# A change to a kernel

A Trainium2 kernel in raw Bass. Each change is traced through the code before it is run; then its result is given, and at the end why.

## The inputs

From the reference program:

~~~python
kernel_name = 'mk_perceiver_d2_seqx_r8_ce5e40'
~~~

The reference program's inputs, by name, type and shape:

~~~text
x: float32 [8, 64, 256]
ctx_2048: float32 [8, 128, 256]
L0_xattn_Wq: float32 [256, 256]
L0_xattn_bq: float32 [256]
L0_xattn_Wkv: float32 [256, 512]
L0_xattn_bkv: float32 [512]
L0_xattn_Wp: float32 [256, 256]
L0_xattn_bp: float32 [256]
L0_attn_Wq: float32 [256, 2048]
L0_attn_Wk: float32 [256, 2048]
L0_attn_Wv: float32 [256, 2048]
L0_attn_Wo: float32 [2048, 256]
L0_attn_lambda_init: float32 [16]
L0_ffn_w_gate: float32 [256, 8]
L0_ffn_w_gate_up: float32 [8, 256, 256]
L0_ffn_w_down: float32 [8, 128, 256]
L0_ffn_w_sh_gate_up: float32 [256, 1024]
L0_ffn_w_sh_down: float32 [512, 256]
L1_xattn_q_w: float32 [256, 2048]
L1_xattn_q_b: float32 [2048]
L1_xattn_k_w: float32 [256, 2048]
L1_xattn_k_b: float32 [2048]
L1_xattn_v_w: float32 [256, 2048]
L1_xattn_v_b: float32 [2048]
L1_xattn_ki_w: float32 [256, 2048]
L1_xattn_ki_b: float32 [2048]
L1_xattn_vi_w: float32 [256, 2048]
L1_xattn_vi_b: float32 [2048]
L1_xattn_o_w: float32 [2048, 256]
L1_xattn_o_b: float32 [256]
L1_xattn_nq_s: float32 [2048]
L1_xattn_nkt_s: float32 [2048]
L1_xattn_nki_s: float32 [2048]
L1_attn_W_latent: float32 [256, 128]
L1_attn_b_latent: float32 [128]
L1_attn_W_d: float32 [256, 2048]
L1_attn_b_d: float32 [2048]
L1_attn_W_proj: float32 [2048, 256]
L1_attn_b_proj: float32 [256]
L1_ffn_Wg: float32 [8, 256]
L1_ffn_w1: float32 [8, 704, 256]
L1_ffn_w3: float32 [8, 704, 256]
L1_ffn_w2: float32 [8, 256, 704]
~~~

## The kernel

This version passes the check below. Parts that the changes do not touch are left out, as marked.

~~~python
from contextlib import ExitStack
import numpy as np
import concourse.bass as bass
from concourse import mybir
ALU = mybir.AluOpType
ACT = mybir.ActivationFunctionType
AX = mybir.AxisListType
# ... lines 8 to 13 stand in the diff
P = 128
D = 256
C2 = D // P
B, T = 8, 64
NT = B * T // P
NTOK = B * T
S = 128
NKT = B
H = 16
HD0 = 16
HW = 64
# ... lines 25 to 28 left out
CHUNKS = 6
WIDE = CHUNKS * P
TILES, SLOTS, RAWS, GATHERS = 15, 16, 4, 4
# ... lines 32 to 34 left out
LN255 = float(np.log(255.0))
RING = 4
# ... lines 37 to 57 left out
def build(nc, x_in, ctx_in, w_x0, w_l0a, w_l0f, w_l1p, w_l1x, w_l1a, w_l1f, gates, vecs, rows, ident_in, mask_in, rope_in, rotm_in, wl_in, out):
    with ExitStack() as top:
        def sem(name):
            return top.enter_context(nc.semaphore(name))
        def sb(name, shape, dt=F32, ctx=top):
            return ctx.enter_context(nc.sbuf_tensor(name, shape, dt))
        ps = top.enter_context(nc.psum_tensor("ps", [P, 8, 512], F32))
        x = sb("x", [P, NT, D])
        xn = sb("xn", [P, NT, D])
# ... lines 67 to 83 left out
        gate = sb("gate", [P, 2, C2, 8])
# ... lines 85 to 101 left out
        ctx = sb("ctx", [P, NKT, D])
        below = sb("below", [P, P], BF16)
        ones_bf = sb("ones_bf", [P, P], BF16)
        before = sb("before", [P, NT, 8], BF16)
# ... lines 106 to 111 left out
        rms = sb("rms", [P, NKT + NT])
# ... lines 113 to 118 left out
        pti = sb("pti", [P, RING, B * S], I16, mp)
# ... lines 120 to 140 left out
        x0 = {n: sem("x0_" + n) for n in (
            "wx_hi", "filled", "mm", "ke", "ve", "dve", "q2", "vr", "vq", "qrep", "kint", "kd", "k1", "kres", "k2", "krep", "idbf", "vti", "vi_t", "vi", "pta",
            "turn", "qkt", "s", "nm", "nb", "e", "pt", "pv", "rs", "out", "y", "at_t", "at_hi", "at_lo")}
        turned_in = [sem("x0_turned_in_%d" % r) for r in range(RING)]
        wv_loaded, wv_hi, wv_lo = sem("wv_loaded"), sem("wv_hi"), sem("wv_lo")
        l0 = {n: sem("l0_" + n) for n in ("lam", "q", "v", "qe", "ke", "ve", "s", "se", "dve", "sh", "e", "d", "t", "te", "pv", "ohi", "olo")}
        ff = {n: sem("ff_" + n) for n in ("lg", "dve", "shift", "e", "comb", "gates", "g", "sg", "h", "hhi", "hlo", "ev")}
        l1 = {n: sem("l1_" + n) for n in ("set", "sqq", "kst", "qst", "sqk", "acck", "accq", "accp", "ms", "var", "placed", "s", "se", "dve", "sh", "e", "p", "t", "te", "u", "uhi", "ulo", "ohi", "olo")}
        la = {n: sem("la_" + n) for n in ("wl", "tab", "kd", "km", "lt", "lte", "dve", "q", "qm", "qe", "s", "sh", "e", "p", "t", "te", "pv", "ohi", "olo")}
        again = {
# ... lines 151 to 157 stand in the diff
        gather_landed = [sem("gather_landed_%d" % r) for r in range(GATHERS)]
        added = sem("added")
        sums_set, xn_stored, WV = wv_hi, wv_lo, H // VG
        def mo_at(name, n):
            return again[name][1] + n
        x_ready = sem("x_ready")
        y_done = sem("y_done")
        stored = sem("stored")
        def mm3(o, a, b, start, stop, **kw):
            nc.tensor.matmul(o, a[0], b[0], start=start, stop=False, **kw)
# ... lines 168 to 187 left out
        def load_block(sp, n, k, m, src, stage, skip=0, first=False):
# ... lines 189 to 194 left out
            block_of = src[bass.ds(m, 1)].rearrange("a p m -> p (a m)")
# ... lines 196 to 199 left out
        def load_first(sp, src, stage, skip=0):
# ... lines 201 to 249 left out
        def hi_part(act, part, i, k, stage, stride=2):
# ... lines 251 to 257 left out
            for src, split in by_parity(part, stage, raw[:, u, cols], dst[:, u, 0:cols.stop - cols.start]):
                last = nc.scalar.activation(split, src, ACT.Copy)
# ... lines 260 to 300 left out
        def ln_dve_norm(dve, n):
            for k in range(2):
                dve.wait_ge(ln_pow, 2 * n + k + 1)
                for t in half(k):
                    last = nc.vector.tensor_scalar(xn[:, t, :], x[:, t, :], mv[:, t, 0:1], rstd[:, t:t + 1], ALU.subtract, ALU.mult)
# ... lines 306 to 323 left out
        def busy(pe, bank, count):
            for _ in range(count):
                nc.tensor.matmul(ps[:, bank, :], ident_bf[:], ident_bf[:].unsqueeze(1).broadcast_to([P, 4, P]), start=True, stop=True)
        def ln_pe(pe, n, base=0, idle=None):
            for t in range(NT):
# ... lines 329 to 332 left out
                for c in range(C2):
                    last = nc.tensor.transpose(ps[:, base + t // 2, ((t % 2) * C2 + c) * P:((t % 2) * C2 + c + 1) * P], xn[:, t, c * P:(c + 1) * P], ident[:])
# ... lines 335 to 338 left out
        def ln_act(act, n, base=0):
            for j in range(2):
                bank, hi, _ = ln_views(j, base)
                act.wait_ge(ln_t, 2 * n + j + 1)
                nc.scalar.activation(hi, bank, ACT.Copy).then_inc(ln_hi, 1)
        def twice_of(part, off):
            return part[:, off:off + D].unsqueeze(1).broadcast_to([1, 2, D])
        def twice(off):
            return row[:, off:off + D].unsqueeze(1).broadcast_to([1, 2, D])
        def y_start(off):
            src = twice(off) if off is not None else zero[:, :].broadcast_to([1, 512])
# ... lines 350 to 365 left out
                dve.wait_ge(x_ready, 2 * n + k + 1)
                ln_dve_stats(dve, n + 1, k)
        def flat(ap):
            return ap.rearrange("p a b -> p (a b)")
        mc = ExitStack()
        ct_hi = sb("ct_hi", [P, C2, B * S], F32R, mc)
        ct_lo = sb("ct_lo", [P, C2, B * S], F32R, mc)
        acc = sb("acc", [P, 2048], ctx=mc)
        m0 = ExitStack()
        wx = sb("wx", [P, C2, 1024], ctx=m0)
        wx_hi = sb("wx_hi", [P, C2, 1024], F32R, m0)
# ... lines 377 to 383 stand in the diff
        ks = sb("ks", [P, NKT * H], ctx=m0)
        kr = sb("kr", [P, NKT * H], ctx=m0)
        vs = sb("vs", [P, C2], ctx=m0)
        vr = sb("vr", [P, C2], ctx=m0)
# ... lines 388 to 394 stand in the diff
        nm = sb("nm", [P, 3], ctx=m0)
        nb = sb("nb", [P, 3], ctx=m0)
        sums = sb("sums", [P, 2, 8], ctx=m0)
        rs = sb("rs", [P, 8], ctx=m0)
        m0.close()
        m1 = ExitStack()
        qh = sb("qh", [P, 512], ctx=m1)
        kh = sb("kh", [P, 512], ctx=m1)
        dd = sb("dd", [P, 2, 256], ctx=m1)
        ddt = sb("ddt", [P, 2, P], ctx=m1)
# ... lines 405 to 420 left out
        h_hi = sb("h_hi", [P, 2, 512], F32R, m2)
        h_lo = sb("h_lo", [P, 2, 512], F32R, m2)
# ... lines 423 to 425 left out
        kst = sb("kst", [P, H, B * S], ctx=m3)
# ... lines 427 to 429 left out
        rk = flat(xn[:, 2:4, :]).rearrange("p (g k) -> p g k", g=4)
# ... lines 431 to 446 left out
        masks = sb("masks", [P, 2, SLOTS], ctx=m5)
        first_at = sb("first_at", [P, NT, P], ctx=m5)
        last_id = sb("last_id", [P, 2], ctx=m5)
        last_at = sb("last_at", [P, 2, NT, P], F32R, m5)
# ... lines 451 to 480 left out
        dw_hi = sb("dw_hi", [P, 2, CHUNKS, D], F32R, m5)
        dw_lo = sb("dw_lo", [P, 2, CHUNKS, D], F32R, m5)
# ... lines 483 to 492 left out
        def setup_sync(sp):
# ... lines 494 to 504 left out
            for dst, src in ((vec, vecs), (mask, mask_in), (rope, rope_in), (gate, gates), (rotm, rotm_in), (wl, wl_in)):
                sp.dma_start(dst[:], src).then_inc(consts, 16)
        CONSTS = 6 * 16
        def clear_idle(eng, buf, signal):
            heads = buf[:, :, 0:H * HW].rearrange("p t (h w) -> p t h w", w=HW)
            eng.memset(heads[:, :, :, 3 * HD0:HW], 0.0).then_inc(signal, 1)
            eng.memset(buf[:, :, H * HW:(H + 2) * HW], 0.0).then_inc(signal, 1)
        def setup_pool(pool):
# ... lines 513 to 518 left out
            nc.gpsimd.tensor_tensor(row_lo, row[:, 0:2 * D], row_hi.bitcast(F32), ALU.subtract).then_inc(row_lo_done, 1)
        def by_head(ap, t):
            return ap[:, t:t + 4, :].rearrange("p t (h e) -> p t h e", e=HD0)
        def slot_of(ap, r, t):
            return ap[:, t:t + 4, 0:H * HW].rearrange("p t (h w) -> p t h w", w=HW)[:, :, :, r * HD0:(r + 1) * HD0]
        def head_bits(ap, t):
            return ap[:, t:t + 4, :].bitcast(BF16).rearrange("p t (h e w) -> p t h e w", e=HD0, w=2)[:, :, :, :, 1]
        row_hi, row_lo, row_one = wa_hi[0:1, 0, 0:2 * D], wa_lo[0:1, 0, 0:2 * D], wa_hi[0:1, 1, 0:P]
# ... lines 527 to 531 left out
        def l0x_pe_before(pe):
# ... lines 533 to 541 left out
            def bias_rows(bank, off):
                for k in range(2):
                    nc.tensor.matmul(ps[:, bank + k, :], row_one, twice_of(row_hi, off), start=True, stop=False, skip_group_check=True)
# ... lines 545 to 597 left out
        def l0x_turn_values(pe, c):
            pe.wait_ge(x0["vti"], 2 * (c + 1))
            pe.wait_ge(x0["qkt"], (3, 6)[c])
            for k in range(NKT):
                last = nc.tensor.transpose(bank_bf(1)[:, k * P:(k + 1) * P], vti[:, c, k * P:(k + 1) * P], ident_bf[:])
            last.then_inc(x0["vi_t"], 1)
        PART = 8
        def turn_bank(pair, part):
            return bank_bf(0 if pair == 0 and part else 1)
        def l0x_turn(pe, pair, part):
            if pair and part:
                pe.wait_ge(x0["qkt"], 2 * pair + part)
            if pair == 1:
                pe.wait_ge(x0["qkt"], 2)
            if (pair, part) in ((1, 1), (3, 0)):
                pe.wait_ge(x0["vi"], pair // 2 + 1)
            cols = slice(pair * 2 * HW, (pair + 1) * 2 * HW)
            tiles = [q_rep[:, t, cols] for t in range(NT)] + [k_rep[:, t, cols] for t in range(NKT)]
# ... lines 616 to 625 stand in the diff
            k, a, t, pair, u = n % 8, (n % 8) // 4, n % 4, n // 8, (n // 8) % 2
            if n < UNITS:
                if k == 0 and n:
                    pe.wait_ge(x0["qkt"], 2 * pair + 2)
                if n == 2:
                    pe.wait_ge(x0["ve"], 2)
                if n >= 3:
                    pe.wait_ge(x0["e"], n - 2)
                for j in range(2):
                    if n == 0:
                        pe.wait_ge(x0["qkt"], j + 1)
                    last = nc.tensor.matmul(slot(n)[:, j * 512:(j + 1) * 512], qkt[64 * a:64 * a + 48, u, t * P:(t + 1) * P],
# ... lines 638 to 654 stand in the diff
                l0x_turn(pe, pair + 1, TURN.index(k))
        def l0x_turn_out(pe, c):
            for t in range(NT):
                last = nc.tensor.transpose(ps[:, 1 + c, t * P:(t + 1) * P], xn[:, t, c * P:(c + 1) * P], ident[:])
            last.then_inc(x0["at_t"], 1)
        def l0x_out(pe, c, tiles):
            pe.wait_ge(x0["at_lo"], c + 1)
            for t in tiles:
                last = y_tile(t, xt(c, t * P, P), (wx_hi[:, c, 3 * D:], wx_lo[:, c, 3 * D:]), False, c == 1)
            if c == 1:
                last.then_inc(x0["y"], 1)
        def l0x_pe(pe):
            l0x_pe_before(pe)
            for n in range(UNITS + VL):
                l0x_pe_unit(pe, n)
                if n in VI_TURN:
                    l0x_turn_values(pe, VI_TURN.index(n))
                if n == UNITS:
                    pe.wait_ge(x0["qkt"], H)
                    pe.wait_ge(x0["out"], H // 4)
                    l0x_turn_out(pe, 0)
                if n == UNITS + 1:
                    pe.wait_ge(consts, CONSTS)
                    pe.wait_ge(x0["e"], UNITS - 1)
# ... lines 679 to 683 left out
                if n == UNITS + 2:
                    l0x_out(pe, 0, half(0))
            l0x_out(pe, 0, half(1))
            pe.wait_ge(x0["out"], H // 2)
            l0x_turn_out(pe, 1)
            busy(pe, 5, 3)
            l0x_out(pe, 1, range(NT))
        def l0x_pool(pool):
            wx_low(pool, 2, 2)
        def wx_low(pool, k, n):
            pool.wait_ge(x0["wx_hi"], n)
# ... lines 695 to 706 stand in the diff
                if n >= 3:
                    pool.wait_ge(x0["e"], n - 2)
                nc.gpsimd.tensor_scalar(nb[:, b:b + 1], nm[:, b:b + 1], qs[:, col:col + 1], LN255, ALU.mult, ALU.add).then_inc(x0["nb"], 1)
# ... lines 710 to 718 stand in the diff
                    wx_low(pool, 3, 3)
# ... lines 720 to 736 stand in the diff
            nc.scalar.activation(row_one, ones[0:1, :], ACT.Copy).then_inc(row_hi_done, 1)
            nc.scalar.activation(row_hi, row[:, 0:2 * D], ACT.Copy).then_inc(row_hi_done, 1)
            act.wait_ge(wk_loaded, 16)
            nc.scalar.activation(wx_hi[:, :, D:2 * D], wx[:, :, D:2 * D], ACT.Copy).then_inc(x0["wx_hi"], 1)
            def weights_hi(k):
                nc.scalar.activation(wx_hi[:, :, k * D:(k + 1) * D], wx[:, :, k * D:(k + 1) * D], ACT.Copy).then_inc(x0["wx_hi"], 1)
            for h in range(2):
                act.wait_ge(ct_t, h + 1)
                nc.scalar.activation(ct_hi[:, :, 512 * h:512 * (h + 1)], ps[:, CT_BANK[h]:CT_BANK[h] + 2, :], ACT.Copy).then_inc(ct_hi_done, 1)
            act.wait_ge(wx_loaded, 16)
            weights_hi(2)
            for j in range(2):
                bank = ln_views(j, CT_BANK[0])[0]
                act.wait_ge(ln_t, j + 1)
                nc.scalar.activation(xt_full[:, :, 2 * j * P:2 * (j + 1) * P].rearrange("p c (t n) -> p t c n", n=P), bank, ACT.Copy).then_inc(ln_hi, 1)
            weights_hi(3)
            nc.scalar.activation(out_one, ones[0:1, :], ACT.Copy).then_inc(row_hi_done, 1)
            nc.scalar.activation(out_hi, row[:, R_BP:R_BP + D], ACT.Copy).then_inc(row_hi_done, 1)
            act.wait_ge(consts, CONSTS)
            act.wait_ge(set_up, SET_UP)
            def rounded(j):
                act.wait_ge(x0["ke"], j + 1)
                nc.scalar.activation(kf[:, 4 * j:4 * j + 4, :], kf[:, 4 * j:4 * j + 4, :], ACT.Identity, bias=rnd[:, 0:1]).then_inc(x0["kint"], 1)
            def values(c):
                act.wait_ge(x0["mm"], 4 + c)
                nc.scalar.activation(vf[:, c, :], flat(ps[:, V_BANK[c]:V_BANK[c] + 2, :]), ACT.Identity, bias=vec[:, XVB + c:XVB + c + 1]).then_inc(x0["ve"], 1)
            def key_part(r, j):
                ready, src, done = (x0["kd"], kf, x0["k1"]) if r == 0 else (x0["kres"], kres, x0["k2"])
                act.wait_ge(ready, j + 1)
                nc.scalar.activation(slot_of(k_rep, r, 4 * j), head_bits(src, 4 * j), ACT.Copy).then_inc(done, 1)
# ... lines 767 to 772 left out
            for r in range(1, 3):
                nc.scalar.activation(slot_of(q_rep, r, 0), slot_of(q_rep, 0, 0), ACT.Copy).then_inc(x0["qrep"], 1)
            key_part(1, 0)
            key_part(1, 1)
            for part in range(2):
                cols = slice(PART * P * part, min(PART * P * (part + 1), NTOK + B * S))
                act.wait_ge(x0["turn"], part + 1)
                nc.scalar.activation(qkt[:, 0, cols], turn_bank(0, part)[:, 0:cols.stop - cols.start], ACT.Copy).then_inc(x0["qkt"], 1)
            values(1)
            act.wait_ge(x0["vr"], 1)
            nc.scalar.activation(vf[:, 0, :], vf[:, 0, :], ACT.Identity, bias=rnd[:, 0:1], scale=vr[:, 0:1]).then_inc(x0["vq"], 1)
            def unit(n):
                k, pair, u = n % 8, n // 8, (n // 8) % 2
                act.wait_ge(x0["nb"], n + 1)
                if n >= RING:
                    act.wait_ge(turned_in[n % RING], (n // RING) * 16)
                if k == 0 and n >= 16:
                    act.wait_ge(x0["out"], pair - 1)
                col = 2 * pair + (n % 4) * H + k // 4
                nc.scalar.activation(ei[:, n % RING, :], slot(n), ACT.Exp, bias=nb[:, n % 3:n % 3 + 1],
                                     scale=qs[:, col:col + 1], accum_out=sums[:, u, k:k + 1]).then_inc(x0["e"], 1)
            for n in range(UNITS):
                unit(n)
            for c in range(C2):
                act.wait_ge(x0["at_t"], c + 1)
                nc.scalar.activation(xt_hi[:, c, :], ps[:, 1 + c, :], ACT.Copy, scale=vs[:, c:c + 1]).then_inc(x0["at_hi"], 1)
# ... lines 799 to 808 stand in the diff
            c = Count(0)
            step = x0["dve"]
            nc.vector.memset(vti[:, 0, 0:2 * P], 0.5).then_inc(x0["filled"], 1)
            clear_idle(nc.vector, k_rep, x0["idbf"])
            dve.wait_ge(ident_loaded, 16)
            nc.vector.tensor_copy(ident_bf[:], ident[:]).then_inc(x0["idbf"], 1)
            dve.wait_ge(set_up, SET_UP)
            for k in range(2):
                dve.wait_ge(x_loaded[k], 16)
                ln_dve_stats(dve, 0, k)
            ln_dve_norm(dve, 0)
# ... lines 820 to 835 left out
            def heads(ap, j):
                return ap[:, 4 * j:4 * j + 4, :].rearrange("p t (h e) -> p (t h) e", e=HD0)
            def in_bank(k):
                return ps[:, k:k + 2, :].rearrange("p b (u e) -> p (b u) e", e=HD0)
            def of_half(ap, j):
                return ap[:, 4 * H * j:4 * H * (j + 1)]
            def per_head(ap, j):
                return of_half(ap, j).unsqueeze(2).broadcast_to([P, 4 * H, HD0])
# ... lines 844 to 868 left out
            nc.vector.scalar_tensor_tensor(heads(qf, 0), in_bank(Q_BANK), 0.25, qr[:].unsqueeze(2).broadcast_to([P, NT * H, HD0]), ALU.mult, ALU.mult).then_inc(x0["q2"], 1)
# ... lines 870 to 878 left out
            def value_scale(k):
                scale_of(vs[:, k:k + 1], vr[:, k:k + 1], 1.0 / 127.0, x0["vr"])
            def value_scaled(k):
                dve.wait_ge(x0["vr"], k + 1)
                nc.vector.tensor_scalar(vf[:, k, :], vf[:, k, :], vr[:, k:k + 1], ROUND, ALU.mult, ALU.add).then_inc(x0["vq"], 1)
            def turned(pair, part):
                cols = slice(PART * P * part, min(PART * P * (part + 1), NTOK + B * S))
                dve.wait_ge(x0["turn"], 2 * pair + part + 1)
                nc.vector.tensor_copy(qkt[:, pair % 2, cols], turn_bank(pair, part)[:, 0:cols.stop - cols.start]).then_inc(x0["qkt"], 1)
            def outputs(pair, u):
                dve.wait_ge(x0["pv"], 8 * pair + 8)
# ... lines 890 to 897 stand in the diff
                if n < UNITS:
                    dve.wait_ge(x0["s"], n + 1)
                    if n >= 3:
                        dve.wait_ge(x0["nb"], n - 2)
                    nc.vector.tensor_reduce(nm[:, n % 3:n % 3 + 1], slot(n), AX.X, ALU.max, negate=True).then_inc(x0["nm"], 1)
                if k == OUT and pair > 0:
                    outputs(pair - 1, 1 - u)
                if k in TURN and pair + 1 < H // 2:
                    turned(pair + 1, TURN.index(k))
            def low(c):
                dve.wait_ge(x0["at_hi"], c + 1)
                nc.vector.scalar_tensor_tensor(xt_lo[:, c, :], ps[:, 1 + c, :], vs[:, c:c + 1], xt_hi[:, c, :].bitcast(F32), ALU.mult, ALU.subtract).then_inc(x0["at_lo"], 1)
            value_max(0)
            value_scale(0)
            for n in range(UNITS + OUT + 1):
                if n == UNITS:
                    low(0)
                unit(n)
                if n in VI_TURN:
                    k = VI_TURN.index(n)
                    dve.wait_ge(x0["vi_t"], k + 1)
                    nc.vector.tensor_copy(vi[:, :, k * P:(k + 1) * P], bank_bf(1).rearrange("p (k d) -> p k d", d=P)).then_inc(x0["vi"], 1)
# ... lines 920 to 941 left out
        def ahead(h):
            n = h + VG - 1
            return divmod(n, VG) if VG <= n < H else None
# ... lines 945 to 970 left out
        def l0a_pv(pe, h, u):
# ... lines 972 to 976 left out
            for b in range(B):
# ... lines 978 to 980 left out
            last.then_inc(l0["pv"], 1)
        def l0a_scores(pe, h, u):
# ... lines 983 to 985 left out
            for b in range(B):
# ... lines 987 to 1039 left out
        def value_hi(act, g):
# ... lines 1041 to 1043 left out
            nc.scalar.activation(flat(wv[:, g % 2, 0]), flat(wv_raw[:]), ACT.Copy).then_inc(wv_hi, 1)
        def l0a_act(act):
# ... lines 1046 to 1048 left out
            nc.scalar.activation(flat(wl_hi[:]), flat(wl[:]), ACT.Copy).then_inc(la["wl"], 1)
            nc.scalar.activation(gate_hi[:].rearrange("p a b e -> p (a b e)"), gate[:].rearrange("p a b e -> p (a b e)"), ACT.Copy).then_inc(ff["gates"], 1)
            def turned(h):
                act.wait_ge(l0["t"], h + 1)
                nc.scalar.activation(flat(ddt[:]), ps[:, 3, 0:2 * P], ACT.Copy).then_inc(l0["te"], 1)
            def after(h, u):
                act.wait_ge(l0["pv"], h + 1)
                if h >= 2:
                    act.wait_ge(b_used, h + N1 - 1)
                nc.scalar.activation(by_batch(ot_hi[:, u, 0, :]), banks45(), ACT.Copy).then_inc(l0["ohi"], 1)
            for h in range(H):
# ... lines 1060 to 1063 left out
                nc.scalar.activation(qh[:], ps[:, 0, :], ACT.Copy).then_inc(l0["qe"], 1)
                act.wait_ge(a_used, N1 + h + 1)
                nc.scalar.activation(kh[:], ps[:, 1, :], ACT.Copy).then_inc(l0["ke"], 1)
# ... lines 1067 to 1089 left out
        def wide(ap, n, k):
            return ap.unsqueeze(2).broadcast_to([P, n, k])
        def l0a_dve(dve):
# ... lines 1093 to 1096 left out
            nc.vector.tensor_tensor(gate_lo[:].rearrange("p a b e -> p (a b e)"), gate[:].rearrange("p a b e -> p (a b e)"),
# ... lines 1098 to 1101 left out
            def values(g, t, bank):
                dve.wait_ge(l0["v"], VG * g + t + 1)
                if g >= 2:
                    dve.wait_ge(l0["pv"], VG * (g - 1))
                nc.vector.tensor_copy(vh[:, g % 2, t, :, :].rearrange("p a d -> p (a d)"), ps[:, bank, :]).then_inc(l0["ve"], 1)
            def head(h, u):
# ... lines 1108 to 1112 left out
                nc.vector.tensor_tensor(st.rearrange("p (f g k) -> p f g k", f=2, g=4), ps[:, 0:2, 0:256].rearrange("p f (g k) -> p f g k", g=4),
                                        mask[:].unsqueeze(1).unsqueeze(1).broadcast_to([P, 2, 4, T]), ALU.add).then_inc(l0["se"], 1)
# ... lines 1115 to 1127 left out
                nc.vector.tensor_scalar(rc[:, 4:8], rc[:, 4:8], lam[:, bass.ds(h, 1)], None, ALU.mult).then_inc(l0["dve"], 1)
# ... lines 1129 to 1148 left out
        def route_copy(act, k):
            act.wait_ge(ff["lg"], 3 * k + 1)
            nc.scalar.activation(lgt[:], ps[0:8, 6, :], ACT.Copy).then_inc(ff["lg"], 1)
# ... lines 1152 to 1194 left out
        def ffn_down(m, u, bank, r0, r1, first, final, closing=False):
            for t in range(NT):
                o = (h_hi[r0:r1, u, t * P:(t + 1) * P], h_lo[r0:r1, u, t * P:(t + 1) * P])
# ... lines 1198 to 1207 left out
        def ffn_act_hi(act, m, u, nb_used):
# ... lines 1209 to 1211 left out
            nc.scalar.activation(h_hi[:, u, :], hh[:, u, :], ACT.Copy).then_inc(ff["hhi"], 1)
        def ffn_dve(dve, n, m, u, routed=None):
# ... lines 1214 to 1221 left out
            nc.vector.tensor_tensor(h_lo[:, u, :], hh[:, u, :], h_hi[:, u, :].bitcast(F32), ALU.subtract).then_inc(ff["hlo"], 1)
        def ffn_add(dve, bank, expert, used, xstep):
            dve.wait_ge(b_used, used)
            for t in range(NT):
                last = nc.vector.scalar_tensor_tensor(x[:, t, :], ps[:, bank + t // 2, (t % 2) * D:(t % 2 + 1) * D],
                                                      comb[:, bass.ds(expert, 1), t], x[:, t, :], ALU.mult, ALU.add)
# ... lines 1228 to 1337 left out
        def summed(m):
            return (l1["accp"] if by_pool(m) else l1["accq"]), sum(by_pool(k) == by_pool(m) for k in range(m + 1))
# ... lines 1340 to 1348 left out
        def query_squares(act, m):
# ... lines 1350 to 1355 left out
            nc.scalar.activation(query_square(m), ps[:, QBANKS[m % 3], :], ACT.Square, bias=vec[:, QB + m:QB + m + 1]).then_inc(l1["sqq"], 1)
# ... lines 1357 to 1380 left out
        def key_scores(pe, m, u):
# ... lines 1382 to 1386 left out
            for b in range(B):
                p, g = place(b)
                last = nc.tensor.matmul(ps[T * p:T * (p + 1), u, g * S:(g + 1) * S], qst[:, m, b * T:(b + 1) * T], kst[:, m, b * S:(b + 1) * S], start=True, stop=True)
# ... lines 1390 to 1396 left out
        def mix_ctx(pe, pair, c):
# ... lines 1398 to 1401 left out
            for b in range(B):
# ... lines 1403 to 1423 left out
        def l1x_pe(pe):
# ... lines 1425 to 1431 left out
            for m in range(H):
                proj_query(pe, m)
                if m == MS_AT:
                    pe.wait_ge(l1["acck"], H)
                    for t in range(NKT):
# ... lines 1437 to 1442 left out
            def query_means():
# ... lines 1444 to 1446 left out
                for b in range(B):
                    p, g = place(b)
                    for k in range(2):
                        tokens = acc[:, 1024 + 512 * k + b * T:1024 + 512 * k + (b + 1) * T]
                        last = nc.tensor.matmul(ps[T * p:T * (p + 1), 2, NKT + g:NKT + g + 1], tokens, ones[:, 0:1], start=k == 0, stop=k == 1)
# ... lines 1452 to 1490 left out
        def l1x_pool(pool):
# ... lines 1492 to 1501 left out
            def root(cols, n):
                pool.wait_ge(l1["var"], n)
                nc.gpsimd.tensor_tensor(rms[:, cols], rms[:, cols], neghalf[:, 0:1].broadcast_to([P, cols.stop - cols.start]), ALU.pow).then_inc(l1["var"], 1)
            for m in range(H):
# ... lines 1506 to 1508 left out
                if m == MS_AT + 1:
                    root(slice(0, NKT), 1)
            root(slice(NKT, NKT + NT), 3)
# ... lines 1512 to 1516 left out
        def l1x_act(act):
# ... lines 1518 to 1526 left out
            def exps(m, u):
                act.wait_ge(l1["sh"], m + 1)
                for g in range(4):
                    k = 4 * u + g
                    last = nc.scalar.activation(pr[:, u, g * S:(g + 1) * S], pr[:, u, g * S:(g + 1) * S], ACT.Exp, bias=mx[:, k:k + 1], scale=rms[:, NKT + g:NKT + g + 1] if m < 2 else 1.0, accum_out=sm[:, k:k + 1])
                last.then_inc(l1["e"], 1)
            def turned(h, u):
# ... lines 1534 to 1536 left out
                nc.scalar.activation(ptx[:, h // 2 % 2, :, :, u * T:(u + 1) * T], ps[:, u, :].rearrange("p (g q t) -> p g q t", g=4, t=T), ACT.Copy).then_inc(l1["te"], 1)
            def mixed(pair, c):
# ... lines 1539 to 1541 left out
                nc.scalar.activation(by_pair(u_hi, c), mixed_in_bank(), ACT.Copy).then_inc(l1["uhi"], 1)
            def outs(h, u):
# ... lines 1544 to 1546 left out
                nc.scalar.activation(ot_hi[:, u, 0, :], ps[:, VALUE_BANK[u], :], ACT.Identity, bias=vec[:, bass.ds(h + VB, 1)]).then_inc(l1["ohi"], 1)
# ... lines 1548 to 1577 left out
        def l1x_dve(dve):
# ... lines 1579 to 1590 left out
            def dispatch_tables():
# ... lines 1592 to 1596 left out
                nc.vector.tensor_scalar(per_p[:, 1:2], idx_p[:, 1:2], float(P), 0.5, ALU.mult, ALU.add).then_inc(mo["table"], 1)
# ... lines 1598 to 1600 left out
                nc.vector.tensor_scalar(per_p[:, 2:3], per_p[:, 0:1], float(NTOK + 1), None, ALU.add).then_inc(mo["table"], 1)
                nc.vector.tensor_scalar(per_p[:, 4:5], per_p[:, 0:1], float(P // 2), None, ALU.is_ge).then_inc(mo["table"], 1)
                nc.vector.tensor_scalar(per_p[:, 5:6], per_p[:, 0:1], float(P // 2), None, ALU.is_lt).then_inc(mo["table"], 1)
                nc.vector.tensor_scalar(below[:], count_j[:], per_p[:, 0:1], None, ALU.is_ge).then_inc(mo["table"], 1)
                nc.vector.tensor_scalar(before[:], count_j[:, 0:32].rearrange("p (e k) -> p e k", k=4)[:, :, 0].unsqueeze(1).broadcast_to([P, NT, 8]), per_p[:, 0:1], float(P), ALU.is_gt, ALU.mult).then_inc(mo["table"], 1)
            for m in range(H):
# ... lines 1607 to 1612 left out
                if m == MS_AT + 1:
                    variance(slice(0, NKT), ps[:, 2, 0:NKT], 1)
                if m == MS_AT + 3:
                    dve.wait_ge(l1["var"], 2)
                    nc.vector.tensor_tensor(acc[:, 0:1024].rearrange("p (t n) -> p t n", n=P), ident[:].unsqueeze(1).broadcast_to([P, NKT, P]),
                                            rms[:, 0:NKT].unsqueeze(2).broadcast_to([P, NKT, P]), ALU.mult).then_inc(l1["set"], 1)
                if m == ONES_AT + 2:
# ... lines 1620 to 1623 left out
                    last.then_inc(l1["placed"], 1)
            dve.wait_ge(l1["placed"], 1)
# ... lines 1626 to 1638 left out
            def scaled(m, u):
                nc.vector.tensor_tensor(mx[:, 4 * u:4 * u + 4], mx[:, 4 * u:4 * u + 4], rms[:, NKT:NKT + NT], ALU.mult).then_inc(l1["sh"], 1)
            def weights(m, u):
# ... lines 1642 to 1645 left out
                nc.vector.tensor_tensor(groups(pr[:, u, :], 4), groups(pr[:, u, :], 4), wide(rc[:, 4 * u:4 * u + 4], 4, S), ALU.mult).then_inc(l1["p"], 1)
# ... lines 1647 to 1649 left out
            def outs(h, u):
                dve.wait_ge(l1["ohi"], h + 1)
                nc.vector.scalar_tensor_tensor(ot_lo[:, u, 0, :], ps[:, VALUE_BANK[u], :], vec[:, bass.ds(h + VB, 1)], ot_hi[:, u, 0, :].bitcast(F32), ALU.add, ALU.subtract).then_inc(l1["olo"], 1)
# ... lines 1653 to 1676 left out
            variance(slice(NKT, NKT + NT), ps[:, 2, NKT:NKT + NT], 4, HD)
# ... lines 1678 to 1683 left out
            nc.vector.tensor_tensor(rk, rk, rms[:, NKT:NKT + NT].unsqueeze(2).broadcast_to([P, NT, S]), ALU.mult).then_inc(l1["placed"], 1)
            dve.wait_ge(l1["placed"], 2)
# ... lines 1686 to 1718 left out
        def l1a_scores(pe, j):
# ... lines 1720 to 1722 left out
            if j in MASK_PE:
                nc.tensor.matmul(ps[:, 3, :], ident_bf[:], mask_bf[:].unsqueeze(1).broadcast_to([P, B, T]), start=True, stop=False, skip_group_check=True)
            apart(pe)
            for b in range(B):
# ... lines 1727 to 1739 left out
        def l1a_pv(pe, j, u):
# ... lines 1741 to 1744 left out
            for b in range(B):
                k0 = T * (b % 2)
                last = nc.tensor.matmul(ps[:, 4 + b % 2, (b // 2) * P:(b // 2 + 1) * P], lat[k0:k0 + T, b // 2, :], dtl[k0:k0 + T, b // 2, :], start=True, stop=True)
            last.then_inc(la["pv"], 1)
# ... lines 1749 to 1811 left out
        def l1a_act(act):
            nc.scalar.activation(mask_bf[:], mask[:], ACT.Copy)
            act.wait_ge(la["wl"], 2)
            act.wait_ge(la["tab"], 1)
            def spread(k, n):
                return ps[:, 2, T * k:T * (k + n)].rearrange("p (a k) -> p a k", a=n).unsqueeze(2).broadcast_to([P, n, B, T])
            def table(k, n):
                return tab[:, k:k + n, :].rearrange("p a (b k) -> p a b k", k=T)
            for dst, src in ((wk_hi, wl_hi), (wk_lo, wl_lo)):
                for c in range(C2):
                    last = nc.scalar.activation(dst[:, c], src[:, c, :].rearrange("p (i e) -> p e i", e=2).unsqueeze(2).broadcast_to([P, 2, 2, T]).bitcast(F32), ACT.Copy)
            last.then_inc(la["wl"], 1)
            nc.scalar.activation(table(0, 2), spread(0, 2), ACT.Copy)
            nc.scalar.activation(table(2, 1), spread(1, 1), ACT.Copy, scale=-1.0)
            nc.scalar.activation(table(3, 1), spread(0, 1), ACT.Copy)
            nc.scalar.activation(parts[:], ps[:, 2, 2 * T:2 * T + H + 2], ACT.Copy).then_inc(la["tab"], 1)
            ln_act(act, 4)
            act.wait_ge(la["lt"], 1)
            nc.scalar.activation(lt[:], ps[:, 2, :], ACT.Identity, bias=vec[:, LB:LB + 1]).then_inc(la["lte"], 1)
            act.wait_ge(la["lt"], 2)
            nc.scalar.activation(lat[:].rearrange("p t d -> p (t d)"), ps[:, 3, :], ACT.Copy).then_inc(la["lte"], 1)
            def turned(j):
                act.wait_ge(la["t"], j + 1)
                nc.scalar.activation(flat(dtl[:]), ps[:, 2, :], ACT.Copy).then_inc(la["te"], 1)
            def outs(j, u):
                act.wait_ge(la["pv"], j + 1)
                if j >= 2:
                    act.wait_ge(b_used, j + NA - 1)
                for a in range(2):
                    last = nc.scalar.activation(by_batch(ot_hi[:, u, a, :]), banks45f(a), ACT.Copy)
                last.then_inc(la["ohi"], 1)
            hi_part(act, "a", 0, NA + 1, L1A)
            for j in range(STEPS):
# ... lines 1845 to 1848 left out
                for g in range(B):
                    last = nc.scalar.activation(pr[:, j % 2, g * T:(g + 1) * T], masked_of(j)[:, g * T:(g + 1) * T], ACT.Exp, bias=mx[:, g:g + 1], scale=HD ** -0.5, accum_out=sm[:, g:g + 1])
# ... lines 1851 to 1862 left out
        def count_of(j):
            return 2 * j + sum(k not in MASK_PE for k in range(j))
        def l1a_dve(dve):
            ln_dve(dve, 4)
            def by_table(dst, bank, bias, e):
                return nc.vector.scalar_tensor_tensor(dst[:], ps[:, bank, :].unsqueeze(1).broadcast_to([P, 2, NTOK]), bias, tab[:, 2 * e:2 * e + 2, :], ALU.add, ALU.mult)
# ... lines 1869 to 1887 left out
            def shifted(j):
                c = Count(count_of(j))
                dve.wait_ge(la["s"], j + 1)
                if j not in MASK_PE:
                    nc.vector.tensor_tensor(groups(st), groups(ps[:, 3, :]), mask[:].unsqueeze(1).broadcast_to([P, 8, T]), ALU.add).then_inc(la["dve"], 1)
# ... lines 1893 to 1922 left out
        def tiles_sync(sp):
            def load_tile(r, slot, first):
                sp.dma_start(tw[:, slot, :, :], w_l1f[bass.ds(first, CHUNKS)].rearrange("k p m -> p k m")).then_inc(tile_loaded[r], 16)
# ... lines 1926 to 1930 left out
            for k in range(2):
                sp.wait_ge(ln_xn, 2 * 5 + k + 1)
                sp.dma_start(xn_d[k * 2 * P:(k + 1) * 2 * P].rearrange("(t p) d -> p t d", p=P), xn[:, 2 * k:2 * k + 2, :]).then_inc(xn_stored, 16)
            sp.wait_ge(mo["expert"], mo_at("expert", 1))
            for m in range(1, TILES):
                r = m % RAWS
                e = sp.value_load(expert_of[0:1, m:m + 1], min_val=0, max_val=E1 - 1)
                if m >= RAWS:
                    sp.wait_ge(mo["up"], mo_at("up", m - RAWS + 1))
                    sp.wait_ge(mo["dw_lo"], mo_at("dw_lo", m - RAWS + 1))
# ... lines 1941 to 1946 left out
            for k in range(2):
                sp.wait_ge(mo["total"], mo_at("total", k + 1))
# ... lines 1949 to 1954 left out
        def l1f_pe(pe):
# ... lines 1956 to 1977 left out
            pe.wait_ge(mo["first_at"], mo_at("first_at", 1))
# ... lines 1979 to 2013 left out
            def down(m):
                u = m % 2
                pe.wait_ge(mo["dw_lo"], mo_at("dw_lo", m + 1))
                pe.wait_ge(mo["h_lo"], mo_at("h_lo", m + 1))
# ... lines 2018 to 2042 left out
        def rows_placed(pe, m):
            i = m - PLACED
            if i == 0:
                pe.wait_ge(mo["last_at"], mo_at("last_at", 2 * NT))
            pe.wait_ge(mo["scaled"], mo_at("scaled", m + 1))
            for t in range(NT):
                nc.tensor.matmul(last_rows(t // 2)[:, t % 2, :], last_at[:, i, t, :], og_hi[:, i, :], start=i == 0 and t % 2 == 0, stop=False, skip_group_check=True)
                last = nc.tensor.matmul(last_rows(t // 2)[:, t % 2, :], last_at[:, i, t, :], og_lo[:, i, :], start=False, stop=i == 1 and t % 2 == 1, skip_group_check=True)
                if i == 1 and t % 2 == 1:
                    last.then_inc(mo["placed"], 1)
        def last_rows(k):
            return ps[:, up_banks(LAST - 1) + k, :].rearrange("p (t d) -> p t d", t=2)
        def l1f_pool(pool):
            def gather(m):
# ... lines 2057 to 2059 left out
                nc.gpsimd.indirect_dma_start(xg[:, r, :], None, xn_d[:, :], bass.IndirectOffsetOnAxis(gather_idx[:, m:m + 1], 0)).then_inc(gather_landed[r], 16)
            def scatter(m):
# ... lines 2062 to 2066 left out
                nc.gpsimd.indirect_dma_start(sums_d[:, :], bass.IndirectOffsetOnAxis(scatter_idx[:, m:m + 1], 0), og[:, m % 2, :], None, compute_op=ALU.add).then_inc(added, 16)
# ... lines 2068 to 2078 left out
        def l1f_act(act):
            def x_copy(m):
# ... lines 2081 to 2083 left out
                nc.scalar.activation(flat(xgt[:, m % 2, :, :]), ps[:, 6 if m else 4, 0:D], ACT.Copy).then_inc(mo["x_copied"], 1)
            def gate_of(m):
# ... lines 2086 to 2088 left out
                if m == LAST:
                    nc.scalar.activation(act_g[:, m % 2, WIDE - P:WIDE], up_gate(m, 0)[:, WIDE - P:WIDE], ACT.Silu, scale=masks[:, 1, m:m + 1])
                    nc.scalar.activation(act_g[:, m % 2, 3 * P:WIDE - P], up_gate(m, 0)[:, 3 * P:WIDE - P], ACT.Silu).then_inc(mo["gate"], 1)
                    nc.scalar.activation(act_g[:, m % 2, P:3 * P], up_gate(m, 0)[:, P:3 * P], ACT.Silu)
                    nc.scalar.activation(act_g[:, m % 2, 0:P], up_gate(m, 0)[:, 0:P], ACT.Silu, scale=masks[:, 0, m:m + 1]).then_inc(mo["gate"], 1)
# ... lines 2094 to 2097 left out
                nc.scalar.activation(act_g[:, m % 2, P:WIDE - P], up_gate(m, 0)[:, P:WIDE - P], ACT.Silu).then_inc(mo["gate"], 1)
            def h_high(m):
# ... lines 2100 to 2102 left out
                nc.scalar.activation(hx_hi[:, m % 2, :], hx[:], ACT.Copy).then_inc(mo["h_hi"], 1)
            def down_high(m):
# ... lines 2105 to 2108 left out
                nc.scalar.activation(dw_hi[:, u, :, :], tw[:, slot_of_tile(m), :, 4 * P:6 * P], ACT.Copy).then_inc(mo["dw_hi"], 1)
            load_table(act, ACT.Silu)
            down_high(0)
            for j in range(2):
                act.wait_ge(ln_t, 2 * 5 + j + 1)
                nc.scalar.activation(xt_full[:, :, 2 * j * P:2 * (j + 1) * P].rearrange("p c (t n) -> p t c n", n=P), ln_views(j, 4)[0], ACT.Copy).then_inc(ln_hi, 1)
# ... lines 2115 to 2117 left out
            act.wait_ge(mo["masks"], mo_at("masks", 2))
# ... lines 2119 to 2126 left out
            for m in (PLACED, LAST):
                act.wait_ge(mo["down"], mo_at("down", m + 1))
                nc.scalar.activation(og_hi[:, m - PLACED, :], ps[:, 7 if m < LAST else 6, 0:D], ACT.Copy, scale=slot_w[:, m:m + 1]).then_inc(mo["row_hi"], 1)
        def l1f_dve(dve):
# ... lines 2131 to 2134 left out
            nc.vector.tensor_scalar(tile_at[:], count_j[:, 0:SLOTS], float(P), None, ALU.mult).then_inc(mo["table"], 1)
# ... lines 2136 to 2143 left out
            nc.vector.tensor_tensor(shift[:], best[:, :, 0:1].broadcast_to([P, NT, 8]), best[:, :, 1:2].broadcast_to([P, NT, 8]), ALU.add).then_inc(step, 1)
# ... lines 2145 to 2153 left out
            nc.vector.tensor_copy(chosen4[:].rearrange("p t e k -> p (t e) k"), chosen[:].rearrange("p t e -> p (t e)").unsqueeze(2).broadcast_to([P, NT * 8, 4])).then_inc(mo["chosen"], 1)
# ... lines 2155 to 2168 left out
            nc.vector.tensor_tensor(first_at[:], count_j[:].unsqueeze(1).broadcast_to([P, NT, P]), own_i[:, 0:NT].unsqueeze(2).broadcast_to([P, NT, P]), ALU.is_equal).then_inc(mo["first_at"], 1)
            dve.wait_ge(mo["ranks"], mo_at("ranks", 2))
            dve.wait_ge(mo["table"], mo_at("table", 11))
            nc.vector.tensor_tensor(begun[:], ps[:, 5, 0:8].unsqueeze(1).broadcast_to([P, SLOTS, 8]), tile_at[:].unsqueeze(2).broadcast_to([P, SLOTS, 8]), ALU.is_le).then_inc(step, 1)
# ... lines 2173 to 2180 left out
            def places(k):
                cols = slice(4 * k, 4 * k + 4)
                nc.vector.tensor_tensor(place_j[:, cols, :], count_j[:].unsqueeze(1).broadcast_to([P, 4, P]), own_row[:, cols].unsqueeze(2).broadcast_to([P, 4, P]), ALU.is_equal).then_inc(mo["place"], 1)
            places(0)
            nc.vector.tensor_tensor(in_tile[:], count_j[:, 0:SLOTS].unsqueeze(1).broadcast_to([P, 8, SLOTS]), own_tile[:].unsqueeze(2).broadcast_to([P, 8, SLOTS]), ALU.is_equal).then_inc(step, 1)
            dve.wait_ge(step, c.up())
            nc.vector.tensor_tensor(token_v[:], in_tile[:], token1[:].rearrange("p k t -> p (k t)").unsqueeze(2).broadcast_to([P, 8, SLOTS]), ALU.mult).then_inc(mo["token_v"], 1)
# ... lines 2188 to 2197 left out
            nc.vector.tensor_tensor(second[:], slot1[:], own[:, 1, :].unsqueeze(2).broadcast_to([P, NT, 8]), ALU.is_equal).then_inc(step, 1)
# ... lines 2199 to 2215 left out
            def product(m):
                dve.wait_ge(mo["gate"], mo_at("gate", m + 1))
                if m:
                    dve.wait_ge(mo["h_lo"], mo_at("h_lo", m))
                if m == LAST:
                    dve.wait_ge(mo["up"], mo_at("up", TILES + 1))
                    for k in range(2):
                        cols = slice(3 * P * (1 - k), 3 * P * (2 - k))
                        dve.wait_ge(mo["gate"], mo_at("gate", TILES + k))
# ... lines 2225 to 2227 left out
            def scaled(m):
                dve.wait_ge(mo["down"], mo_at("down", m + 1))
                if m >= PLACED:
                    dve.wait_ge(mo["row_hi"], mo_at("row_hi", m - PLACED + 1))
# ... lines 2232 to 2236 left out
            def h_low(m):
                dve.wait_ge(mo["h_hi"], mo_at("h_hi", m + 1))
                nc.vector.tensor_tensor(hx_lo[:, m % 2, :], hx[:], hx_hi[:, m % 2, :].bitcast(F32), ALU.subtract).then_inc(mo["h_lo"], 1)
            def down_low(m):
                r, u = m % RAWS, m % 2
                dve.wait_ge(mo["dw_hi"], mo_at("dw_hi", m + 1))
                nc.vector.tensor_tensor(dw_lo[:, u, :, :], tw[:, slot_of_tile(m), :, 4 * P:6 * P], dw_hi[:, u, :, :].bitcast(F32), ALU.subtract).then_inc(mo["dw_lo"], 1)
# ... lines 2244 to 2246 left out
            for k in range(2):
                nc.vector.tensor_scalar(masks[:, k, :], odd_of[:], float(k), per_p[:, 4 + k:5 + k], ALU.is_equal, ALU.max).then_inc(mo["masks"], 1)
            def last_places():
# ... lines 2250 to 2252 left out
                for i in range(2):
                    for t in range(NT):
                        nc.vector.tensor_scalar(last_at[:, i, t, :], count_j[:], float(t * P), last_id[:, i:i + 1], ALU.add, ALU.is_equal).then_inc(mo["last_at"], 1)
# ... lines 2256 to 2276 left out
            for k in range(2):
                dve.wait_ge(mo["placed"], mo_at("placed", k + 1))
                nc.vector.tensor_tensor(x[:, 2 * k:2 * k + 2, :], x[:, 2 * k:2 * k + 2, :], last_rows(k), ALU.add).then_inc(mo["total"], 1)
# ... lines 2280 to 2393 left out
~~~

## The check

Each version is built for the chip and then run in the instruction-level simulator with its race detector on. The run must end, and the outputs must be finite and agree with the reference within bounds. A version can fail by a data race, a semaphore race, a deadlock, NaN or inf, wrong values, a read of memory that it has not written, or a refusal by the build. The simulator fills memory that was never written with NaN and refuses most reads of bytes that still belong to an earlier tile.

## Change 1, to the kernel above

~~~diff
--- before.py
+++ after.py
@@ -8,6 +8,7 @@
 F32 = mybir.dt.float32
 F32R = mybir.dt.float32r
 BF16 = mybir.dt.bfloat16
+FP16 = mybir.dt.float16
 I16 = mybir.dt.int16
 I32 = mybir.dt.int32
 U32 = mybir.dt.uint32
@@ -151,7 +152,7 @@
             "logits": ("wx_hi", 3), "chosen": ("filled", 2), "counts": ("mm", 5), "over": ("ke", 2), "ranks": ("ve", 2), "token_v": ("dve", 13), "place": ("q2", 1),
             "tokens": ("vr", 2), "weight_v": ("vq", 2), "weights": ("qrep", 3), "dve": ("kint", 2), "shift": ("kd", 2), "tanh": ("k1", 2), "expert": ("kres", 2),
             "gather_at": ("k2", 2), "scatter_at": ("krep", 2), "x_t": ("idbf", 3), "x_copied": ("vti", 4),
-            "masks": ("turn", 16), "first_at": ("e", 64), "row_hi": ("pt", 62), "last_at": ("qkt", 16), "placed": ("at_lo", 2), "total": ("y", 1), "h_hi": ("vi", 2), "h_lo": ("vi_t", 2), "dw_hi": ("pta", 2), "dw_lo": ("out", 8), "up": ("s", 64), "gate": ("nm", 64), "h": ("nb", 64),
+            "masks": ("turn", 16), "first_at": ("e", 64), "row_hi": ("pt", 0), "last_at": ("qkt", 16), "placed": ("at_lo", 2), "total": ("y", 1), "h_hi": ("vi", 2), "h_lo": ("vi_t", 2), "dw_hi": ("pta", 0), "dw_lo": ("out", 8), "up": ("s", 64), "gate": ("nm", 64), "h": ("nb", 64),
             "down": ("pv", 64), "scaled": ("rs", 8), "count": ("at_t", 2), "table": ("at_hi", 2)}
         mo = {n: x0[first] for n, (first, _) in again.items()}
         tile_loaded, TURNED = turned_in, 16 * H * NT // RING
@@ -377,7 +378,7 @@
         wx_lo = sb("wx_lo", [P, C2, 1024], F32R, m0)
         qf = sb("qf", [P, NT, D], ctx=m0)
         kf = sb("kf", [P, NKT, D], ctx=m0)
-        pt = sb("pt", [P, RING, B * S], BF16, m0)
+        ptj = sb("ptj", [P, RING, B * S], I16, m0)
         kres = sb("kres", [P, NKT, D], ctx=m0)
         qs = sb("qs", [P, NT * H], ctx=m0)
         qr = sb("qr", [P, NT * H], ctx=m0)
@@ -388,7 +389,7 @@
         q_rep = sb("q_rep", [P, NT, (H + 2) * HW], BF16, m0)
         k_rep = sb("k_rep", [P, NKT, (H + 2) * HW], BF16, m0)
         vti = sb("vti", [P, C2, B * S], BF16, m0)
-        vi = sb("vi", [P, NKT, D], BF16, m0)
+        vi = sb("vi", [P, NKT, D], FP16, m0)
         qkt = sb("qkt", [P, 2, NTOK + B * S], BF16, m0)
         ei = flat(kres[:]).bitcast(I16).rearrange("p (r n) -> p r n", r=RING)
         vf = acc[:].rearrange("p (c n) -> p c n", c=C2)
@@ -616,10 +617,14 @@
             for k, tile in enumerate(tiles[PART * part:PART * (part + 1)]):
                 last = nc.tensor.transpose(turn_bank(pair, part)[:, k * P:(k + 1) * P], tile, ident_bf[:])
             last.then_inc(x0["turn"], 1)
-        ACT_CASTS = (61, 63)
-        UNITS, CAST, VL, TURN, OUT = NT * H, 4, 7, (2, 4), 6
+        UNITS, VL, TURN, OUT = NT * H, 6, (2, 4), 5
+        FP16_UNIT = float(2 ** 24)
+        def turned_unit(n):
+            return (pti, ptj)[n // RING % 2][:, n % RING, :]
         def slot(m):
             return flat(ps[:, 2 + 2 * (m % 3):4 + 2 * (m % 3), :])
+        def value_cols(q):
+            return 256 + 128 * (q % 2)
         def exists(i, n):
             return not isinstance(i, int) or n >= 0
         def l0x_pe_unit(pe, n):
@@ -638,17 +643,16 @@
                                             qkt[64 * a:64 * a + 48, u, NTOK + j * 512:NTOK + (j + 1) * 512], start=True, stop=True)
                 last.then_inc(x0["s"], 1)
             if n >= VL:
-                q, kp = divmod(n - VL, 8)
-                if kp == 0 and q > 0:
-                    pe.wait_ge(x0["out"], q)
+                m = n - VL
+                q, kp = divmod(m, 8)
+                if kp == 0 and q > 1:
+                    pe.wait_ge(x0["out"], q - 1)
                 if kp == 0 and q % 4 == 0:
                     pe.wait_ge(x0["vi"], q // 4 + 1)
-                if n - VL in ACT_CASTS:
-                    pe.wait_ge(x0["pta"], ACT_CASTS.index(n - VL) + 1)
-                else:
-                    pe.wait_ge(x0["pt"], n - VL + 1 - sum(m < n - VL for m in ACT_CASTS))
+                pe.wait_ge(turned_in[m % RING], (m // RING + 1) * 16)
+                at = value_cols(q) + 16 * kp
                 for kk in range(NKT):
-                    last = nc.tensor.matmul(ps[:, 0, 256 + 16 * kp:272 + 16 * kp], pt[:, (n - VL) % RING, kk * P:(kk + 1) * P],
+                    last = nc.tensor.matmul(ps[:, 0, at:at + 16], turned_unit(m)[:, kk * P:(kk + 1) * P].bitcast(FP16),
                                             vi[:, kk, q * 32 + (kp // 4) * HD0:q * 32 + (kp // 4) * HD0 + HD0], start=kk == 0, stop=kk == NKT - 1)
                 last.then_inc(x0["pv"], 1)
             if k in TURN and pair + 1 < H // 2:
@@ -695,12 +699,6 @@
             cols = slice(k * D, (k + 1) * D)
             nc.gpsimd.tensor_tensor(wx_lo[:, :, cols], wx[:, :, cols], wx_hi[:, :, cols].bitcast(F32), ALU.subtract).then_inc(wx_split, 1)
         def l0x_pool_units(pool):
-            def unit(n):
-                r = n % RING
-                pool.wait_ge(turned_in[r], (n // RING + 1) * 16)
-                if n >= RING:
-                    pool.wait_ge(x0["pv"], n - RING + 1)
-                nc.gpsimd.tensor_copy(pt[:, r, :], pti[:, r, :]).then_inc(x0["pt"], 1)
             def bias(n):
                 col, b = 2 * (n // 8) + (n % 4) * H + n % 8 // 4, n % 3
                 pool.wait_ge(x0["nm"], n + 1)
@@ -710,9 +708,8 @@
             def value_ints(c, j):
                 pool.wait_ge(x0["vq"], c + 1)
                 nc.gpsimd.tensor_tensor(vti[:, c, j * 512:(j + 1) * 512], vf[:, c, j * 512:(j + 1) * 512], rnd[:, :].broadcast_to([P, 512]), ALU.subtract).then_inc(x0["vti"], 1)
-            for n in range(UNITS + CAST):
-                if n < UNITS:
-                    bias(n)
+            for n in range(UNITS):
+                bias(n)
                 if n in (0, 1, 13, 14):
                     value_ints(n // 13, n % 13)
                 if n == 2:
@@ -720,17 +717,15 @@
                 if n == 5:
                     pool.wait_ge(row_hi_done, 4)
                     nc.gpsimd.tensor_tensor(out_lo, row[:, R_BP:R_BP + D], out_hi.bitcast(F32), ALU.subtract).then_inc(row_lo_done, 1)
-                if n >= CAST and n - CAST not in ACT_CASTS:
-                    unit(n - CAST)
             lo_part(pool, "a", 0, L0A[0], L0A)
             value_lo(pool, 0)
         def l0x_sync(sp):
             for n in range(UNITS):
                 r = n % RING
                 sp.wait_ge(x0["e"], n + 1)
-                if n >= RING:
-                    sp.wait_ge(x0["pt"], n - RING + 1)
-                sp.dma_start_transpose(pti[:, r, :].rearrange("p (k q) -> p k q", q=P), ei[:, r, :]).then_inc(turned_in[r], 16)
+                if n >= 2 * RING:
+                    sp.wait_ge(x0["pv"], n - 2 * RING + 1)
+                sp.dma_start_transpose(turned_unit(n).rearrange("p (k q) -> p k q", q=P), ei[:, r, :]).then_inc(turned_in[r], 16)
         def l0x_act(act):
             act.wait_ge(row_loaded, 16)
             act.wait_ge(set_up, 1)
@@ -799,10 +794,6 @@
                 if c == 0:
                     act.wait_ge(l0["lam"], 1)
                     nc.scalar.activation(lam[:], ps[:, 4, 0:H], ACT.Exp, scale=-1.0).then_inc(l0["lam"], 1)
-                    for m in ACT_CASTS:
-                        act.wait_ge(turned_in[m % RING], (m // RING + 1) * 16)
-                        act.wait_ge(x0["pv"], m - RING + 1)
-                        nc.scalar.activation(pt[:, m % RING, :], pti[:, m % RING, :], ACT.Copy).then_inc(x0["pta"], 1)
                     hi_part(act, "a", 0, L0A[0], L0A)
                     value_hi(act, 0)
         def l0x_dve(dve):
@@ -890,8 +881,9 @@
                 nc.vector.reciprocal(rs[:], sums[:, u, :]).then_inc(x0["rs"], 1)
                 dve.wait_ge(x0["rs"], pair + 1)
                 for a in range(2):
-                    last = nc.vector.tensor_tensor(xn[:, :, bass.ds(32 * pair + HD0 * a, HD0)], ps[:, 0, 256 + 64 * a:320 + 64 * a].rearrange("p (t e) -> p t e", t=NT),
-                                                   rs[:, 4 * a:4 * a + 4].unsqueeze(2).broadcast_to([P, NT, HD0]), ALU.mult)
+                    at = value_cols(pair) + 64 * a
+                    last = nc.vector.scalar_tensor_tensor(xn[:, :, bass.ds(32 * pair + HD0 * a, HD0)], ps[:, 0, at:at + 64].rearrange("p (t e) -> p t e", t=NT), FP16_UNIT,
+                                                          rs[:, 4 * a:4 * a + 4].unsqueeze(2).broadcast_to([P, NT, HD0]), ALU.mult, ALU.mult)
                 last.then_inc(x0["out"], 1)
             def unit(n):
                 k, pair, u = n % 8, n // 8, (n // 8) % 2
~~~

### Trace

1. Hunks in order.
 - FP16 is added.
 - `row_hi` base goes ("pt",62) to 0, and `dw_hi` base goes ("pta",2) to 0.
 - `pt` (BF16) becomes `ptj` (I16), same shape.
 - `vi` becomes FP16.
 - `ACT_CASTS` and `CAST` go; VL goes 7 to 6, OUT goes 6 to 5; `turned_unit` and `value_cols` arrive.
 - The PE's PV matmuls use bank 0 columns 256..383 or 384..511 by q parity, wait on `x0["out"]` one pair later, and wait on `turned_in`.
 - The Pool casts, the SP wait on `pt` and the ACT casts go; SP waits on `pv`.
 - DVE `outputs` uses `scalar_tensor_tensor` with FP16_UNIT.

2. Semaphore bases. Did any increment of `pt` or `pta` survive? The only printed increments were the Pool `unit` (62) and the ACT casts (2), and all are removed. Bases of 0 match. `turned_in` still gets 64/4 × 16 = 256 per ring entry, which equals `TURNED`.

3. Arithmetic. An int16 of 0..255 read as FP16 is a subnormal, n × 2^-24. Products with the integers in `vi`, about ±127, are exact, and `FP16_UNIT` = 2^24 restores the scale in `outputs`. FP16 holds those integers exactly. Both matmul operands are 2-byte FP16, and one PSUM tensor input plus SBUF `rs` is legal for VectorE. The Trainium skill does not say how TensorE treats FP16 subnormals; the arithmetic itself gives no wrong value.

4. Space and names. RING·B·S = 4·1024 elements of 2 bytes for `ptj`, as for `pt`; `vi` stays 2 bytes. `ptj` is first written by the transpose of unit 4 and read by PV m=4 after `turned_in[0]` reaches 32. Every half is written before it is read.

5. Transpose ring. Unit n writes `(pti, ptj)[n // 4 % 2][:, n % 4]`. Units 0..3 use pti, 4..7 use ptj, and 8 reuses pti[0] after `pv >= 1`, which is unit 0's PV. Unit 63 waits pv >= 56, which is unit 55's PV, the previous holder of ptj[3]. Could two DMAs on one `turned_in[r]` mix their counts? DMA n waits for `e >= n+1`, and ACT unit n first waits `turned_in[n % RING] >= (n // RING)*16`, so DMA n-4 has landed. That also protects `ei`. No mix is possible.

6. Deadlock. DMA 8 needs pv 1, issued at PE n=6. At n=6 the PE needs e >= 4 and turned_in[0] >= 16, neither depending on unit 8. The last trip, n=69, gives m=63 and needs turned_in[3] >= 256. The loop runs to `UNITS + VL` = 70 on the PE. On DVE it runs to UNITS+OUT+1 = 70, so n=69 has k=5 and outputs pair 7, which needs pv 64 from PE n=69. The ACT wait `out >= pair - 1` at n=16 needs out 1, made at DVE n=13. The counts close.

7. PV bank 0, PE against DVE. `pv = 8p+8` is signalled at PE n = 8p+13, and DVE runs `outputs(p)` at its unit n = 8p+13, after that unit's reduce. It reads `ps[:, 0, at:at + 64]`. For p=0 that is n=13, columns 256..383, all 128 partitions. Then PE n=14 starts PV m=8, with q=1 and at=384, again in bank 0. Formerly `if kp == 0 and q > 0: pe.wait_ge(x0["out"], q)` held it for out >= 1. Now `q > 1` skips the wait for q=1, and for q=2 it asks only out >= 1, which is pair 0.

8. Does another line order them? At n=14 the PE waits e >= 12 (unit 11), and for PV turned_in[0] >= 48 (DMA 8) and, for q=1, nothing more. Unit 11's `e` rests on `nb` 12 and so `nm` 12, which DVE issues before `outputs(0)`. At n=15, e >= 13 rests on nm 13, also earlier. At n=16, e >= 14 rests on nm 14, made by unit 13's reduce, still before `outputs(0)`. `s`, `vi` and `qkt` 4 (made at unit 12) likewise precede it. Only at n=17, through e >= 15 and nm 15, is DVE known to be past it. PVs m=8, 9 and 10 are therefore unordered with the DVE read.

9. Are disjoint columns enough? The addresses do not overlap, so no bytes are shared. The Trainium skill's page "PSUM — Partial Sum Buffer" states that two engines in the same bank and 32-partition quadrant at once collide even at disjoint columns, with no arbitration and wrong reads. TensorE writes all four quadrants of bank 0 and VectorE reads all four. The column split does not answer this. The same pattern repeats for p=1..6; at q=2, `out >= 1` shows only that pair 0 was read while pair 1 may still be being read.

10. Timing on the natural schedule. DVE must finish the reduce of unit 13 (1024 PSUM elements) before `outputs(0)`, while PE needs unit 11's exp and DMA 8. PV m=8 may come before the read; m=9 or m=10 may fall inside it. No instruction forbids the overlap.

11. Own-engine hazards. `start=True` clears `has_written` over bank 0, but each 16-column group of eight matmuls is consecutive and finished before the next, so old data stays. Same-parity reuse, q=2 over q=0, is held by out >= 1.

12. Removed ACT waits. The casts carried `pv >= 58` and `pv >= 60` ahead of `hi_part(act, "a", ...)`. The latter followed the PE work at n=UNITS+1. Does `hi_part` overwrite `out_hi` or `out_one` before the PE reads them? `row_hi` lies in `wa_hi`, but the placement of `out_hi`, the waits inside `hi_part` and the lines after `UNITS + 1` are left out. This stays undecided. Likewise, buffers that reuse the bytes of `pti` after its scope are not shown.

13. Weighing. Values, counts, space and the ring trace clean. The one fault on printed lines is the bank 0 access of step 8: PE writes pair q+1 while VectorE may be reading pair q, with the former wait on `out` relaxed by one pair. It is first met at p=0. The remaining doubt is whether disjoint columns in one bank are reported; the lost ACT waits add a smaller risk of an ordinary race. The forecast is a PSUM bank conflict, reported as a data race.

Verdict before the run: it fails with a data race (chance of passing: 42 in 100).

### Result

The version failed with a data race.

~~~text
PsumBankConflict: PSUM bank conflict (core 0): DVE READ(ps) and the earlier PE WRITE(ps) both use PSUM bank 0, partitions 0-31, and nothing orders them: the earlier instruction is PE instruction #290 and engine DVE is only synchronized with PE instructions through #280.
Prior Instruction I-5261 :  PE Matmult out=[dt.float32@ps_set+384:[[4096, 128], [1, 16]]] in=[dt.float16@vi_set+1824:[[2048, 128], [1, 16]], dt.float16@pti_set+896:[[4096, 128], [1, 128]]] start_tensor_calc=False stop_tensor_calc=True tile_size=(128, 128) tile_position=(0, 0)  update:S[x0_pv]++1
Current Instruction I-3292 : DVE TensorScalarPtr wait:S[x0_rs]>=1 out=[dt.float32@xn_set:[[1024, 128], [256, 4], [1, 16]]] in=[dt.float32@ps_set+256:[[4096, 128], [1, 64]], 16777216, dt.float32@rs_set:[[8, 128], [1, 4], [0, 16]]] op0=AluOpType.mult reverse0=False op1=AluOpType.mult reverse1=False apply_transpose=False is_tensor_scalar_addr=False is_scalar_tensor_tensor=True is_tensor_tensor_scan=False negate_second_output=False 
~~~

## Trying a fix

Step 8 found it. DVE's read at ps 256, pair 0, meets PE instruction #290: ps 384, `vi` 1824 (7·256+32) and `pti` 896 make it m=8's last matmul. DVE is synchronized only through #280. Waiting for `out` >= q before each new pair restores the order.

~~~diff
--- before.py
+++ after.py
@@ -646,6 +646,6 @@
                 m = n - VL
                 q, kp = divmod(m, 8)
-                if kp == 0 and q > 1:
-                    pe.wait_ge(x0["out"], q - 1)
+                if kp == 0 and q > 0:
+                    pe.wait_ge(x0["out"], q)
                 if kp == 0 and q % 4 == 0:
                     pe.wait_ge(x0["vi"], q // 4 + 1)
~~~

PV m=8q at PE n=8q+14-8 now waits for `outputs(q-1)`, made at DVE n=8q+5. That read needs only pv 8q and s 8q+6, both signalled by the PE one trip earlier, so no cycle arises. Every pair from q=1 to 7 is covered; no count or space changes. The remaining risk is a second race behind the removed Pool and ACT waits, in buffers whose placement is left out. Chance of passing: 77 in 100.

The patched version passed the check.

The run confirms the restored wait: pairs 1 to 7 pass, though the patched version was not run on a chip. The patch cures the fault and gives up the overlap of a pair's first PV with the previous pair's read; the column split stays, without that use. The forecast's "needs only pv 8q and s 8q+6" is false: DVE also waits for `nb` >= 8q+3 and for `rs`, without a cycle. The feared second race did not show.

## Why change 1 failed

The deciding rule, in the message and in the Trainium skill's page "PSUM — Partial Sum Buffer", goes by bank and partitions, so the columns that `value_cols` separates still conflict. Before the change, `q > 0` with `pe.wait_ge(x0["out"], q)` held each pair's first PV until the previous pair had been read.

On a chip. The fault would do harm whenever the two accesses overlap: the page gives an error and wrong reads at disjoint columns of one bank and quadrant.

The trace in hindsight. The verdict was right. Steps 7 to 9 decided it: the relaxed `out` wait, the missing other order, and the bank rule.

Step 8 is false in "`qkt` 4 (made at unit 12)": ACT gives 2, DVE units 2 and 4 make 3 and 4, and units 10 and 12 make 5 and 6. The conclusion stands.

Step 13's doubt about disjoint columns is settled: they are reported. Step 12 rested on left-out lines; the patched version keeps those casts removed and passes, so no race was reported there. Step 3's FP16 subnormals pass in the simulator.

To carry over. When a PSUM result is double-buffered by columns and the wait for its consumer is relaxed by one turn, check whether both halves lie in one bank and share a quadrant; if so, the old wait, or some other order between the two engines' accesses, is still needed.
